# A change to a kernel

A Trainium2 kernel in raw Bass. Each change is traced through the code before it is run; then its result is given, and at the end why.

## The inputs

The reference program's inputs, by name, type and shape:

~~~text
x: float32 [4, 512, 128]
ctx_1024: float32 [4, 77, 128]
itok_BxS_0_255: int32 [4, 512]
mask_BxSxS2_if1: int32 [4, 512, 77]
mask_BxS2_bk0: bool [4, 77]
mask_SxS2_bk1: bool [512, 77]
L0_xattn_Wq: float32 [128, 128]
L0_xattn_bq: float32 [128]
L0_xattn_Wk: float32 [128, 128]
L0_xattn_bk: float32 [128]
L0_xattn_Wv: float32 [128, 128]
L0_xattn_bv: float32 [128]
L0_ffn_ln_g: float32 [128]
L0_ffn_ln_b: float32 [128]
L0_ffn_attn_w: float32 [128, 128]
L0_ffn_attn_b: float32 [128]
L0_ffn_gate_w: float32 [128, 8]
L0_ffn_w1: float32 [8, 128, 512]
L0_ffn_b1: float32 [8, 512]
L0_ffn_w2: float32 [8, 512, 128]
L0_ffn_b2: float32 [8, 128]
L0_ffn_next_w: float32 [128, 128]
L0_ffn_next_b: float32 [128]
L1_xattn_Wqkv: float32 [128, 384]
L1_xattn_bqkv: float32 [384]
L1_xattn_Wo: float32 [128, 128]
L1_xattn_bo: float32 [128]
L1_ffn_gate_w: float32 [8, 128]
L1_ffn_gate_proj_w: float32 [8, 256, 128]
L1_ffn_up_proj_w: float32 [8, 256, 128]
L1_ffn_down_proj_w: float32 [8, 128, 256]
L2_xattn_Wq: float32 [128, 128]
L2_xattn_bq: float32 [128]
L2_xattn_Wk: float32 [128, 128]
L2_xattn_bk: float32 [128]
L2_xattn_Wv: float32 [128, 128]
L2_xattn_bv: float32 [128]
L2_xattn_Wo: float32 [128, 128]
L2_xattn_bo: float32 [128]
L2_ffn_weight_q: int8 [128, 128]
L2_ffn_weight_scale: float32 [128]
L2_ffn_bias: float32 [128]
L3_xattn_Wqkv: float32 [4, 384, 128]
L3_xattn_bqkv: float32 [4, 384]
L3_xattn_Wo: float32 [4, 128, 128]
L3_xattn_bo: float32 [4, 128]
L3_xattn_Wq_c: float32 [4, 128, 128]
L3_xattn_Wkv_c: float32 [4, 256, 128]
L3_xattn_Wo_c: float32 [4, 128, 128]
L3_xattn_Wg: float32 [4, 512, 128]
L3_xattn_Wu: float32 [4, 512, 128]
L3_xattn_Wd: float32 [4, 128, 512]
L3_xattn_n1: float32 [4, 128]
L3_xattn_n2: float32 [4, 128]
L3_xattn_n3: float32 [4, 128]
L3_xattn_nf: float32 [128]
L3_ffn_router_w: float32 [128, 8]
L3_ffn_router_b: float32 [8]
L3_ffn_expert_w: float32 [8, 128, 128]
L3_ffn_expert_b: float32 [8, 128]
~~~

## The kernel

This version passes the check below. Parts that the changes do not touch are left out, as marked.

~~~python
import numpy as np
import concourse.bass as bass
from concourse import mybir
from contextlib import ExitStack
from itertools import zip_longest
P = 128
B, S, D = 4, 512, 128
NI = S // P
NT = B * NI
SC = 77
SK = SC + SC % 2
MASK_W = (SC + 3) // 4
G, HG, HR = 4, 4, 32
# ... lines 14 to 37 left out
ROW_W = 4 * P + E8
U_WK, U_WQ, U_WV, U_WO, U_BQ, U_BV, U_BO, U_W = 0, 512, 640, 768, 896, 1024, 1152, 1280
L_QKV, L_WO, L_BQKV, L_BO, L_ATT = 0, 384, 512, 896, 1024
# ... lines 41 to 46 left out
        self.idle, self.full, self.slots, self.holds, self.earlier = {}, {}, {}, {}, {}
# ... lines 48 to 65 left out
    def slot(self, ring, tile):
        if tile not in self.slots:
            if not self.idle[ring]:
                self.idle[ring].append(self.slots[self.full[ring].pop(0)][1])
            at = self.idle[ring].pop(0)
            self.earlier[tile] = self.holds.get((ring, at))
            self.holds[ring, at] = tile
            self.slots[tile] = ring, at
            self.full[ring].append(tile)
        return self.slots[tile][1]
    def freed(self, ring, tile):
        self.slot(ring, tile)
        return ("free", self.earlier[tile]) if self.earlier[tile] else None
class Marks:
    def __init__(self, table, engine):
        self.table, self.engine = table, engine
        self.known, self.latest = {}, None
    def made(self, name, *events):
        name = f"{self.engine}_{name}"
        self.latest = (name, self.table.step(name, 1, events))
        return self.table.sem(name), 1
    def landed(self, name, *events):
        self.table.step(name, 16, events)
        return self.table.sem(name), 16
    def own(self):
        return {self.latest[0]: self.latest[1]} if self.latest else {}
    def need(self, *events):
        out = {}
        for ev in events:
            if ev is None:
                continue
            for name, n in (ev if isinstance(ev, dict) else self.table.value.get(ev, {})).items():
                if self.known.get(name, 0) < n:
                    out[name] = max(n, out.get(name, 0))
        self.known.update(out)
        return [(self.table.sem(name), n) for name, n in out.items()]
class Rehearsal:
    def then_inc(self, *a):
        return self
# ... lines 105 to 121 left out
def beside(*phases):
    return [sum((part or [] for part in row), []) for row in zip_longest(*phases)]
UNITS = [
# ... lines 125 to 134 left out
def cross_steps(n):
    u = UNITS[n]
    def prepare(b):
        s = [[("stats", "u", n, b)]] if u["first"] else []
        s += [([("apply", "u", n, b)] if u["first"] else []) + [("kv_project", n, b)], [("kv_cut", n, b)],
              [("kv_spread", n, b, 0)], [("kv_spread", n, b, 2)] + ([("turn", "u", n, b)] if u["first"] else []),
              [("q_project", n, b)], [("q_cut", n, b)]]
        return s
    def scores(b):
        s = [[("q_turn", n, b, 0)]]
        for g in range(G):
            for half in range(2):
                s.append([("max", n, b, g, half)] + ([("q_full", n, b, g - 1)] if half and g else [])
                         + ([("q_turn", n, b, 1)] if g == 0 and half else []))
        return s
    def attend(b):
        tiles = [[("logits", n, b, k // 2, k % 2)] for k in range(2 * G)]
        tiles[2].insert(0, ("q_full", n, b, G - 1))
        tiles[3] += [("values", n, b, 0)]
        tiles[5] += [("values", n, b, 1)]
        tiles[6] += [("o_out", "u", n, b, 0)]
        tiles[7] += [("values", n, b, 2), ("o_turn", "u", n, b, 0)]
        return tiles + [[("o_norm", "u", n, b, 0)], [("values", n, b, 3)]]
    def finish(b):
        s = [[("o_out", "u", n, b, 1)], [("o_turn", "u", n, b, 1)], [("o_norm", "u", n, b, 1)], []]
        if u["proj"]:
# ... lines 161 to 167 stand in the diff
    for row, step in placed:
        rows[row].append(step)
    return rows
def self_steps(l):
# ... lines 172 to 204 stand in the diff
    first = [[[[("stats", "f0", 0, b)], [("apply", "f0", 0, b), ("stats", "f0", 1, b)], [("apply", "f0", 1, b)], [], [],
               [("turn", "f0", 0, b)], [("turn", "f0", 1, b)], [("f0_attn", b)]],
              [[("f0_hidden", b, i)] for i in range(NI)],
              [[("f0_down", b)], [], [("f0_next", b)]]] for b in range(B)]
    first[1][0] = beside(first[1][0], [[("masks1",)], [], [], [("mask_turn", "l1")]])
# ... lines 210 to 212 left out
    items = [[[[("f1_hidden", b, x, c)] for c in range(2)], [[("f1_down", b, x, i)] for i in range(2)],
              [[("f1_add", b, x)]]] for b in range(B) for x in range(E8)]
    items[0][0] = beside(items[0][0], [[("choose", k)] for k in range(3)])
    items[1][0] = beside(items[1][0], [[("admit", k)] for k in range(3)], [[("extras",)]])
    every += items + cross_steps(3)
    items = [[[[("stats", "f2", 0, b)], [("apply", "f2", 0, b), ("quantise", b)], [], [], [("turn", "f2", 0, b)]],
              [[("f2_matmul", b)]], [[("stats", "in", 0, b)], [("apply", "in", 0, b)]]] for b in range(B)]
    items[0][0] = beside(items[0][0], [[("clear",)]])
    every += items
    for l in range(NL):
        project, rotate, items = self_steps(l)
# ... lines 224 to 263 left out
def build(nc, io):
    F32, BF, I32, FR = mybir.dt.float32, mybir.dt.bfloat16, mybir.dt.int32, mybir.dt.float32r
    U8, I8 = mybir.dt.uint8, mybir.dt.int8
    ALU, ACT, AX = mybir.AluOpType, mybir.ActivationFunctionType, mybir.AxisListType
    ORDER = program_order()
    with ExitStack() as ctx:
        T = Table(nc, ctx)
        def sb(name, shape, dt=F32):
            return ctx.enter_context(nc.sbuf_tensor(name, shape, dt))
        def bufs(ring, n, make):
            T.ring(ring, n)
            return [make(i) for i in range(n)]
        A = sb("A", [P, 8192])
        w1 = A[:, 0:4096].rearrange("p (e f) -> p e f", e=E8)
        w2 = A[:, 4096:8192].rearrange("p (e c d) -> p e c d", e=E8, c=4)
        gate1 = A[:, 0:2048].rearrange("p (e h) -> p e h", e=E8)
# ... lines 280 to 288 stand in the diff
        x = sb("x", [P, NT, D])
        hT = sb("hT", [P, B, S])
        hn = bufs("hn", 2, lambda n: sb(f"hn{n}", [P, NI, D]))
# ... lines 292 to 298 stand in the diff
        bias_q_raw = sb("bias_q", [P, NT * SK // 2])
        bias_k_raw = sb("bias_k", [P, B * S // 2])
        bias_q = bias_q_raw[:, :].bitcast(BF).rearrange("p (t k) -> p t k", t=NT)
        bias_k = bias_k_raw[:, :].bitcast(BF).rearrange("p (b s) -> p b s", b=B)
        k_extra = bias_q_raw[:, 0:G * SK].rearrange("p (g k) -> p g k", g=G)
        qkv = sb("qkv", [P, NI, 3 * D])
        rope_b = sb("rope_b", [P, NI * 2 * D])
        cst = sb("cst", [P, CONST_W])
        ident_b = sb("ident_b", [P, P], BF)
        causal_b = sb("causal_b", [P, P], BF)
        cumul_b = sb("cumul_b", [P, 2 * P], BF)
        vec = sb("vec", [P, VEC_W])
        rows = sb("rows", [P, ROW_W])
# ... lines 312 to 314 left out
        ctxT = sb("ctxT", [P, B, SK])
        expert_b = sb("expert_b", [E8, D])
        wq8_words = sb("wq8", [P, D // 4], I32)
        wqb = sb("wqb", [P, D], BF)
        moments = bufs("moments", 3, lambda n: sb(f"moments{n}", [P, NI * 9]))
        rstd = bufs("rstd", 3, lambda n: sb(f"rstd{n}", [P, NI]))
        f2x = bufs("f2x", 2, lambda n: sb(f"f2x{n}", [P, 2 * NI + S // 2]))
# ... lines 322 to 328 stand in the diff
        acc = bufs("acc", 2, lambda n: ps(f"acc{n}", [P, S]))
        def const(name):
            a, w = CONST_COLS[name]
            return cst[:, a:a + w]
        ident = const("ident")
# ... lines 334 to 377 left out
        def sync(e):
            m = Marks(T, "sp")
            need, landed = m.need, m.landed
# ... lines 381 to 419 left out
            def f0_down(b):
                if b == B - 1:
                    for w in need(("f0_down", b)):
                        e.wait_ge(*w)
                    for dst, name in ((gate1, "gate1"), (up1, "up1"), (down1, "down1")):
                        e.dma_start(dst, io[name]).then_inc(*landed("load_experts1", ("experts1",)))
            def masks1():
# ... lines 427 to 429 left out
                e.dma_start(am_w, io["attn_mask"].rearrange("(i p) k -> p i k", p=P)).then_inc(*landed("load_masks1"))
                e.dma_start(pm_w, io["pad_mask"].partition_broadcast(P)).then_inc(*landed("load_masks1", ("masks1",)))
            def extras():
                for w in need(("values", 2, B - 1, G - 1)):
                    e.wait_ge(*w)
                e.dma_start(k_extra, io["k_extra"]).then_inc(*landed("load_extras", ("extras",)))
            def masks3(k):
                if k == 0:
# ... lines 438 to 440 left out
                    e.dma_start(seg_i, io["seg"]).then_inc(*landed("load_segments", ("segments",)))
            def out_project(kind, k, b):
                if kind == "s" and b == B - 1 and k + 1 < NL:
                    attention_weights(k + 1)
                elif kind == "s" and b == B - 1:
                    T.slot("att_w", ("att_w", NL))
                    for w in need(T.freed("att_w", ("att_w", NL))):
                        e.wait_ge(*w)
                    e.dma_start(att_w[:, 0:E8 * D], io["expert_w"]).then_inc(*landed("load_experts3", ("experts3",)))
# ... lines 450 to 470 stand in the diff
                yield
            for b in range(B):
# ... lines 473 to 475 left out
        def tensor(e):
            m = Marks(T, "pe")
# ... lines 478 to 484 stand in the diff
                for b in range(B):
                    tile = ("mask_turn", name, b)
                    s = wide[T.slot("wide", tile)]
                    for w in need(T.freed("wide", tile), ("mask_q", name)):
# ... lines 489 to 494 left out
                s = wide[T.slot("wide", tile)]
                ring, held = norm_of(kind, k, b)[4]
                src = hn[T.slot(ring, held)]
                for w in need(T.freed("wide", tile), ("quantised", b) if kind == "f2" else ("applied", kind, k, b)):
# ... lines 499 to 505 left out
                s = wide[T.slot("wide", tile)]
                for w in need(T.freed("wide", tile), ("unit", n)):
# ... lines 508 to 514 left out
                s = wide[T.slot("wide", tile)]
                for w in need(T.freed("wide", tile), ("turned", "u", n if UNITS[n]["first"] else n - 1, b)):
# ... lines 517 to 527 left out
            def q_turn(n, b, pair):
                tile, qt = ("q_turn", n, b, pair), cut_queries(("qt", n, b))
                s = wide[T.slot("wide", tile)]
                for w in need(T.freed("wide", tile), ("q_high", n, b), ("q_twin", n, b)):
# ... lines 532 to 541 left out
            def scores_max(n, b, g, half):
                masked, tile = UNITS[n]["masked"], ("max", n, b, g, half)
                s = wide[T.slot("wide", tile)]
                q = q_g[T.slot("q_g", ("q_g", n, b, g // 2))][:, g % 2, :]
                for w in need(T.freed("wide", tile)):
                    e.wait_ge(*w)
                for tt in range(2):
                    t = 2 * half + tt
                    bank = s[:, S * tt:S * tt + HG * SK].rearrange("p (i k) -> p i k", i=HG)
# ... lines 551 to 557 left out
                i_mm.then_inc(*made("scores", tile))
            def logits(n, b, g, hp):
                masked, tile = UNITS[n]["masked"], ("logits", n, b, g, hp)
                s = wide[T.slot("wide", tile)]
                q = q_g[T.slot("q_g", ("q_g", n, b, g // 2))][:, g % 2, :]
                for w in need(T.freed("wide", tile), ("mask_k", masked) if masked else None):
                    e.wait_ge(*w)
                for ii in range(2):
                    i = 2 * hp + ii
                    bank = s[0:SC, S * ii:S * ii + S]
                    if masked:
                        mm(bank, ident_b[0:SC, 0:SC], bias_k[0:SC, b, :], stop=False)
                    if ii == 0:
                        for w in need(("q_filled", n, b, g)):
                            e.wait_ge(*w)
                    i_mm = mm(bank, kx[:, i, g, SK * b:SK * b + SC], q[:, :], start=not masked)
                i_mm.then_inc(*made("logits", tile, *([("free", ("q_g", n, b, g // 2))] if hp and g % 2 else [])))
            def values(n, b, g):
                tile = ("o", "u", n, b, g // 2)
                a = acc[T.slot("acc", tile)]
                if g % 2 == 0:
                    for w in need(T.freed("acc", tile)):
                        e.wait_ge(*w)
                for w in need(("prob", n, b, g, 0), ("prob", n, b, g, 1)):
                    e.wait_ge(*w)
                for i in range(HG):
                    p = prob[T.slot("prob", ("prob", n, b, g, i // 2))]
                    at0 = head_at(g, i)
                    i_mm = mm(a[HR * i:HR * i + HR, :], vx[0:SC, b, at0:at0 + HR], p[0:SC, S * (i % 2):S * (i % 2) + S],
                              start=g % 2 == 0, stop=g % 2 == 1)
                i_mm.then_inc(*made("values", ("values", n, b, g), ("free", ("prob", n, b, g, 0)),
                                    ("free", ("prob", n, b, g, 1)), *([tile] if g % 2 else [])))
            def o_turn(kind, k, b, g):
                tile = ("o_turn", kind, k, b, g)
                s, src = wide[T.slot("wide", tile)], oT[T.slot("oT", ("oT", kind, k, b, g))]
                for w in need(T.freed("wide", tile), ("oT", kind, k, b, g)):
# ... lines 594 to 596 left out
                i_mm.then_inc(*made("o_turn", tile, ("free", ("oT", kind, k, b, g))))
            def out_turn(kind, k, b):
                tile = ("out_turn", kind, k, b)
                s, src = wide[T.slot("wide", tile)], o_tok[T.slot("o_tok", ("o_tok", kind, k, b))]
                for w in need(T.freed("wide", tile), ("o_norm", kind, k, b, G // 2 - 1)):
# ... lines 602 to 606 left out
                tile, held = ("out_project", kind, k, b), ("oT", kind, k, b, "out")
                s, src = wide[T.slot("wide", tile)], oT[T.slot("oT", held)]
# ... lines 609 to 612 left out
                for w in need(T.freed("wide", tile), held):
# ... lines 614 to 620 left out
                s, t = wide[T.slot("wide", tile)], prob[T.slot("prob", held)]
                for w in need(T.freed("wide", tile), ("turned", "f0", 1, b)):
# ... lines 623 to 626 left out
                s = wide[T.slot("wide", tile)]
                for w in need(T.freed("wide", tile), ("experts0",), ("f0_hT", b)):
# ... lines 629 to 634 left out
                s, h = wide[T.slot("wide", tile)], hid[T.slot("hid", held)]
                for w in need(T.freed("wide", tile), ("f0_gelu", b)):
# ... lines 637 to 645 left out
                s, y2 = wide[T.slot("wide", tile)], prob[T.slot("prob", ("f0_out", b))]
                for w in need(T.freed("wide", tile), ("f0_biased", b)):
# ... lines 648 to 653 left out
                s = wide[T.slot("wide", tile)]
                for w in need(T.freed("wide", tile), ("turned", "g1", 0, b)):
# ... lines 656 to 668 left out
                s = wide[T.slot("wide", tile)]
                for w in need(T.freed("wide", tile), ("experts1",), ("turned", "g1", 0, b)):
# ... lines 671 to 687 left out
                s = wide[T.slot("wide", tile)]
                qb = f2x[T.slot("f2x", ("f2", b))][:, 2 * NI:].bitcast(BF)
                for w in need(T.freed("wide", tile), ("turned", "f2", 0, b)):
# ... lines 691 to 696 left out
                s, wt = wide[T.slot("wide", tile)], att_w
                for w in need(T.freed("wide", tile), ("att_w", l), ("turned", "s", l, b)):
# ... lines 699 to 703 left out
            def qk_turn(l, b, g):
                tile = ("sqk_turn", l, b, g)
                s = wide[T.slot("wide", tile)]
                for w in need(T.freed("wide", tile), ("sq_cut", l, b), ("sk_cut", l, b)):
                    e.wait_ge(*w)
                turn_queries(s[:, 0:S], cut_queries(("sqt", l, b)), g)
# ... lines 710 to 725 stand in the diff
                for w in need(T.freed("acc", tile), ("smax_in", l, b, g)):
                    e.wait_ge(*w)
                turn_queries(a, cut_queries(("sqt", l, b)), g).then_inc(
                    *made("q_turn", tile, *([("free", ("sqt", l, b))] if g == G - 1 else [])))
            def self_logits(l, b, g, j, h0):
                tile = ("slogits", l, b, g, j, h0)
                s, qk = wide[T.slot("wide", tile)], q_g[T.slot("q_g", ("sq", l, b, g))]
                for w in need(T.freed("wide", tile), ("sq_filled", l, b, g)):
                    e.wait_ge(*w)
                for jj in (j,) if j < 2 else (2, 3):
                    for i in (h0, h0 + 1):
                        r, at0 = slice(HR * i, HR * i + HR), S * (i - h0) + (S // 2 if jj == 3 else 0)
                        i_mm = mm(s[:, at0:at0 + S - P * jj], qk[r, 1, P * jj:P * jj + P], qk[r, 0, P * jj:S])
                ends = [("free", ("sq", l, b, g))] if (j, h0) == (2, 2) else []
                i_mm.then_inc(*made("logits", tile, *ends))
            def self_values(l, b, g, j):
# ... lines 742 to 749 left out
                for i in range(HG):
# ... lines 751 to 755 left out
                    at1 = pitch * (i % 2) + at_key
                    p = prob[T.slot("prob", pb)][:, at1:at1 + S - P * j]
                    at0 = head_at(g, i)
# ... lines 759 to 761 left out
                    ends += [tile] + ([("free", ("vs", l, b))] if g == G - 1 else [])
# ... lines 763 to 765 left out
                s, wt = wide[T.slot("wide", tile)], ffn_w
                for w in need(T.freed("wide", tile), ("ffn_w", l), ("turned", "f3", l, b)):
# ... lines 768 to 815 left out
                        s = wide[T.slot("wide", tile)]
                        for w in need(T.freed("wide", tile) if half == 0 else None, ("experts3",)):
# ... lines 818 to 820 left out
            do = dict(mask_turn=mask_turn, turn=turn, kv_project=kv_project, q_project=q_project, q_turn=q_turn,
                      q_full=q_full, max=scores_max, logits=logits, values=values, o_turn=o_turn, out_turn=out_turn,
                      out_project=out_project, f0_attn=f0_attn, f0_hidden=f0_hidden, f0_down=f0_down, f0_next=f0_next,
# ... lines 824 to 831 left out
        def vector(e):
# ... lines 833 to 838 left out
            for i in range(HG):
                for g in range(G):
                    e.tensor_copy(kx[:, i, g, :], small[:, 0:1].broadcast_to([P, B * SK])).then_inc(*made("begin"))
            for w in need(("const",)):
                e.wait_ge(*w)
            e.tensor_copy(ident_b[:, :], ident).then_inc(*made("begin"))
            e.tensor_copy(causal_b[:, :], const("causal")).then_inc(*made("begin"))
            e.tensor_copy(cumul_b[:, 0:P], const("cumul")).then_inc(*made("begin"))
            e.memset(cumul_b[:, P:2 * P], 1.0).then_inc(*made("begin"))
            for w in need(("small",)):
                e.wait_ge(*w)
            e.tensor_copy(wqb[:, :], wq8_words[:, :].bitcast(I8)).then_inc(*made("begin"))
# ... lines 851 to 857 stand in the diff
            yield
            def stats(kind, k, b):
# ... lines 860 to 937 left out
            def kv_spread(n, b, i0):
# ... lines 939 to 941 left out
                for i in (i0, i0 + 1):
                    r = slice(HR * i, HR * i + HR)
                    e.scalar_tensor_tensor(out=kx[r, i, :, SK * b:SK * b + SK], in0=high[r],
                                           scalar=const("pick")[r, 1:2], in1=whole[r], op0=ALU.mult,
                                           op1=ALU.add).then_inc(*made("kv", *([("kv", n, b)] if i == HG - 1 else [])))
            def q_project(n, b):
# ... lines 948 to 951 left out
                e.tensor_tensor(qkv[:, :, 0:D], by_tile(s[:, 0:S]),
                                wt[:, U_BQ:U_BQ + D].unsqueeze(1).broadcast_to([P, NI, D]), ALU.add).then_inc(
                    *made("q", ("free", ("q_project", n, b)), *ends))
            def q_cut(n, b):
                dh = UNITS[n]["dh"]
                qt = cut_queries(("qt", n, b))
                src = qkv[:, :, 0:D].rearrange("p t (h r) -> p t h r", r=dh)[:, :, 0:16, :]
                for w in need(own(), T.freed("hid", ("qt", n, b))):
                    e.wait_ge(*w)
                high = qt[:, :, :, 0:dh]
                high_part(high, src).then_inc(*made("q", ("q_top", n, b)))
                for w in need(own()):
                    e.wait_ge(*w)
# ... lines 965 to 971 stand in the diff
                for w in need(own()):
                    e.wait_ge(*w)
                return e.tensor_tensor(v[:, :, :, MROW + 1], top, v[:, :, :, MROW], ALU.subtract)
            def scores_max(n, b, g, half):
                tile = ("max", n, b, g, half)
                s = wide[T.slot("wide", tile)]
# ... lines 978 to 981 left out
                e.tensor_reduce(maxima[g % 2][:, 2 * half:2 * half + 2, :], v, AX.X, ALU.max, negate=True).then_inc(
                    *made("max", ("free", tile)))
                if half == 1:
                    fill_maxima(cut_queries(("qt", n, b)), g).then_inc(*made("max_in", ("max_in", n, b, g)))
            def o_norm(kind, k, b, g):
                dh = UNITS[k]["dh"] if kind == "u" else 8
                tile, held = ("o_turn", kind, k, b, g), ("o_tok", kind, k, b)
                s, ot = wide[T.slot("wide", tile)], o_tok[T.slot("o_tok", held)]
# ... lines 990 to 999 left out
            def out_project(kind, k, b):
# ... lines 1001 to 1210 left out
                    e.tensor_copy(seg, seg_i).then_inc(*made("mask"))
                    for w in need(own()):
                        e.wait_ge(*w)
                    e.tensor_scalar(seg_lo, seg, -float(LOOKBACK), None, ALU.add).then_inc(*made("mask"))
# ... lines 1215 to 1224 left out
                    e.tensor_tensor(late, late, bq, ALU.max).then_inc(*made("mask"))
# ... lines 1226 to 1230 left out
            def qkv_project(l, b, half):
# ... lines 1232 to 1234 left out
                bias = wt[:, L_BQKV:L_BQKV + 3 * D].unsqueeze(1).broadcast_to([P, 2, 3 * D])
# ... lines 1236 to 1247 left out
            def cut_q(l, b):
                qt, src = cut_queries(("sqt", l, b)), rot[:, :, 0:16, :]
                for w in need(own(), T.freed("hid", ("sqt", l, b)), ("rotated", l, b)):
                    e.wait_ge(*w)
                high_part(qt[:, :, :, 0:PART], src).then_inc(*made("cut", ("sq_top", l, b)))
                for w in need(own()):
                    e.wait_ge(*w)
                e.tensor_tensor(qt[:, :, :, 2 * PART:3 * PART], src, qt[:, :, :, 0:PART], ALU.subtract).then_inc(
                    *made("cut", ("sq_cut", l, b)))
            def cut_k(l, b):
# ... lines 1258 to 1262 left out
                for w in need(own()):
                    e.wait_ge(*w)
                e.tensor_tensor(k_tok[:, :, :, PART:2 * PART], src, k_tok[:, :, :, 0:PART], ALU.subtract).then_inc(
# ... lines 1266 to 1285 stand in the diff
                for w in need(("f3_silu", l, b, c)):
                    e.wait_ge(*w)
                e.tensor_tensor(h[:, c, :], s[:, S:2 * S], h[:, c, :], ALU.mult).then_inc(
                    *made("f3_mul", ("f3_mul", l, b, c), ("free", ("f3_hidden", l, b, c))))
            def f3_add(l, b):
# ... lines 1291 to 1295 left out
            def m_route(b):
# ... lines 1297 to 1299 left out
                e.tensor_tensor(lg, acc[T.slot("acc", ("m_route", b))][:, 0:NI * E8].rearrange("p (i e) -> p i e", e=E8),
                                rows[:, R_RB:R_RB + E8].unsqueeze(1).broadcast_to([P, NI, E8]), ALU.add).then_inc(
# ... lines 1302 to 1333 left out
            do = dict(stats=stats, apply=apply, kv_project=kv_project, kv_cut=kv_cut, kv_spread=kv_spread,
# ... lines 1335 to 1338 left out
                      causal_max=causal_max, f3_hidden=f3_hidden, f3_add=f3_add, m_route=m_route, m_softmax=m_softmax,
# ... lines 1340 to 1342 left out
                    do[kind](*at)
                yield
# ... lines 1345 to 1355 stand in the diff
            def copy(out, src):
                return e.activation(out, src, ACT.Copy, bias=0.0, scale=1.0)
# ... lines 1358 to 1361 left out
                    s = wide[T.slot("wide", tile)]
                    for w in need(tile, ("values", after, B - 1, G - 1) if after is not None else None):
# ... lines 1364 to 1366 left out
            def turn(kind, k, b):
                tile, ends = ("turn", kind, k, b), []
                s = wide[T.slot("wide", tile)][:, 0:S]
                if kind == "f0":
                    held = ("f0_in", b)
                    t = prob[T.slot("prob", held)]
                    for w in need(tile, T.freed("prob", held) if k == 0 else None):
# ... lines 1374 to 1376 left out
                    else:
                        i_op = e.activation(t[:, S:2 * S], s, ACT.Identity, bias=vec[:, V_LNB:V_LNB + 1],
                                            scale=vec[:, V_LNG:V_LNG + 1])
# ... lines 1380 to 1383 left out
                else:
                    at0 = V_N1 + k if kind == "s" else V_N3 + k if kind == "f3" else V_N2 + k - 4 if k >= 4 else None
# ... lines 1386 to 1392 left out
                s = wide[T.slot("wide", tile)]
# ... lines 1394 to 1403 left out
            def logits(n, b, g, hp):
                tile, pb = ("logits", n, b, g, hp), ("prob", n, b, g, hp)
                s, p = wide[T.slot("wide", tile)], prob[T.slot("prob", pb)]
                for w in need(tile, T.freed("prob", pb)):
                    e.wait_ge(*w)
                e.activation(p[0:SC, :], s[0:SC, :], ACT.Exp, bias=0.0, scale=1.0).then_inc(
                    *made("exp", pb, ("free", tile)))
            def o_out(kind, k, b, g):
# ... lines 1412 to 1415 left out
            def out_turn(kind, k, b):
# ... lines 1417 to 1449 left out
            def qk_turn(l, b, g):
                tile, held = ("sqk_turn", l, b, g), ("sq", l, b, g)
                s = wide[T.slot("wide", tile)]
                for w in need(tile, T.freed("q_g", held)):
                    e.wait_ge(*w)
                copy(q_g[T.slot("q_g", held)][:, :, :].rearrange("p g s -> p (g s)"), s[:, :]).then_inc(
                    *made("q", ("sqk_copied", l, b, g), ("free", tile)))
# ... lines 1457 to 1462 left out
            def self_logits(l, b, g, j, h0):
                tile, pb = ("slogits", l, b, g, j, h0), ("sprob", l, b, g, j, h0)
                s, p = wide[T.slot("wide", tile)], prob[T.slot("prob", pb)]
                n, pitch = self_tile(j)
# ... lines 1467 to 1478 left out
            def m_softmax(b):
# ... lines 1480 to 1482 left out
                e.activation(pv, pv, ACT.Exp, bias=0.0, scale=1.0).then_inc(*made("exp", ("m_exp", b)))
# ... lines 1484 to 1488 left out
            do = dict(mask_turn=mask_turn, turn=turn, q_turn=q_turn, q_full=q_full, logits=logits, o_out=o_out,
                      out_turn=out_turn, f0_hidden=f0_hidden, f0_next=f0_next, choose=choose, f1_hidden=f1_hidden,
                      qk_turn=qk_turn, self_full=self_full, self_logits=self_logits, f3_hidden=f3_hidden,
# ... lines 1492 to 1496 left out
        def gpsimd(e):
            m = Marks(T, "pool")
            need, made, own = m.need, m.made, m.own
            e.memset(small[:, 0:1], 0.0).then_inc(*made("begin", ("blank",)))
            e.memset(vx[:, :, :], 0.0).then_inc(*made("begin"))
            for w in need(own()):
                e.wait_ge(*w)
            for b in range(B):
                e.memset(heads_of(vx[:, b, :])[:, :, :, VSUM], 1.0).then_inc(*made("begin"))
# ... lines 1506 to 1512 stand in the diff
                mo, held = moments[T.slot("moments", ("moments", kind, k, b))], ("rstd", kind, k, b)
                for w in need(own(), ("variance", kind, k, b), T.freed("rstd", held)):
                    e.wait_ge(*w)
                e.tensor_tensor(rstd[T.slot("rstd", held)][:, :], mo[:, 8 * NI:9 * NI], const("minus_half"),
                                ALU.pow).then_inc(*made("rstd", held))
            def q_cut(n, b):
                dh, qt = UNITS[n]["dh"], cut_queries(("qt", n, b))
                for w in need(own(), T.freed("hid", ("qt", n, b))):
                    e.wait_ge(*w)
                e.memset(qt[:, :, :, MROW:HR], 0.0).then_inc(*made("q"))
                for w in need(own(), ("q_top", n, b)):
                    e.wait_ge(*w)
                e.tensor_copy(qt[:, :, :, PART:PART + dh], qt[:, :, :, 0:dh]).then_inc(*made("q", ("q_twin", n, b)))
                if UNITS[n]["alibi"]:
                    for w in need(own()):
                        e.wait_ge(*w)
                    e.memset(qt[:, :, :, KROW:KROW + 1], 1.0).then_inc(*made("q"))
                    e.tensor_copy(qt[:, :, :, QROW], const("position").unsqueeze(2).broadcast_to([P, NI, 16])).then_inc(
                        *made("q", ("q_twin", n, b)))
            def out_project(kind, k, b):
                if kind == "u" and not UNITS[k]["bias_o"]:
                    return
                if kind == "u":
                    stream, v = UNITS[k]["stream"], UNITS[k]["v"] + 1
                    bias = unit_w[T.slot("unit_w", ("unit_w", k))][:, U_BO:U_BO + P]
                else:
                    stream, v = "y", 3 * k + 1
                    bias = att_w[:, L_BO:L_BO + P]
# ... lines 1541 to 1544 left out
                e.tensor_tensor(dst, dst, bias.unsqueeze(1).broadcast_to([P, NI, D]), ALU.add).then_inc(
# ... lines 1546 to 1552 left out
            def f0_next(b):
                dst, y2 = tiles(x, b), prob[T.slot("prob", ("f0_out", b))]
                for w in need(own(), ("f0_after", b)):
                    e.wait_ge(*w)
                e.tensor_tensor(dst, dst, by_tile(y2[:, S:2 * S]), ALU.add).then_inc(
                    *made("out", ("x", 2, b), ("free", ("f0_out", b))))
            def clear():
# ... lines 1560 to 1565 stand in the diff
                for buf in v_self:
                    for t in range(NI):
                        e.memset(heads_of(buf[:, t, :])[:, :, :, VSUM], 1.0).then_inc(*made("clear", ("cleared",)))
# ... lines 1569 to 1574 left out
            def masks3(k):
                if k == 0:
                    for w in need(own(), ("values", 3, B - 1, G - 1), ("kv", 3, B - 1)):
                        e.wait_ge(*w)
                    e.memset(bias_q[:, :, :], 0.0).then_inc(*made("mask", ("mask_cleared", "l3")))
            def rotate(l, b, k):
                qk = qkv[:, :, 0:2 * D].rearrange("p t (h r) -> p t h r", r=8)
                cs = const("cos").rearrange("p (t r) -> p t r", t=NI)
                sn = const("sin").rearrange("p (t r) -> p t r", t=NI)
                if k < 2:
                    before = ("sk_cut", l, b - 1) if b else ("kv", 3 + l, B - 1)
                    to, other = slice(4 * k, 4 * k + 4), slice(4 - 4 * k, 8 - 4 * k)
                    for w in need(("qkv_added", l, b, 0), ("qkv_added", l, b, 1), before):
                        e.wait_ge(*w)
                    e.tensor_tensor(rot[:, :, :, to], qk[:, :, :, other],
                                    sn[:, :, to].unsqueeze(2).broadcast_to([P, NI, 32, 4]), ALU.mult).then_inc(*made("rope"))
                elif k < 4:
                    t = slice(2 * k - 4, 2 * k - 2)
                    for w in need(own()):
                        e.wait_ge(*w)
                    e.tensor_tensor(qk[:, t], qk[:, t], cs[:, t].unsqueeze(2).broadcast_to([P, 2, 32, 8]),
                                    ALU.mult).then_inc(*made("rope"))
                else:
                    t = slice(2 * k - 8, 2 * k - 6)
                    for w in need(own()):
                        e.wait_ge(*w)
                    e.tensor_tensor(rot[:, t], rot[:, t], qk[:, t], ALU.add).then_inc(
                        *made("rope", *([("rotated", l, b)] if k == 5 else [])))
            def cut_q(l, b):
                qt = cut_queries(("sqt", l, b))
# ... lines 1605 to 1610 left out
            def cut_k(l, b):
# ... lines 1612 to 1789 left out
~~~

## The check

Each version is built for the chip and then run in the instruction-level simulator with its race detector on. The run must end, and the outputs must be finite and agree with the reference within bounds. A version can fail by a data race, a semaphore race, a deadlock, NaN or inf, wrong values, a read of memory that it has not written, or a refusal by the build. The simulator fills memory that was never written with NaN and refuses most reads of bytes that still belong to an earlier tile.

## Change 1, to the kernel above

~~~diff
--- before.py
+++ after.py
@@ -161,7 +161,7 @@
             return s + [[("out_turn", "u", n, b)], [("out_project", "u", n, b)], [("unit_end", n, b)]]
         return s + [[("add_o", n, b), ("unit_end", n, b)]]
     return [[prepare(b), scores(b), attend(b), finish(b)] for b in range(B)]
-CAUSAL_TILES = [[(1, 0), (1, 1)], [(0, 0), (2, 2)], [(2, 0), (2, 1)], [(3, 0), (3, 1)], [(3, 2), (3, 3)]]
+CAUSAL_TILES = [((0, 1), (1,)), ((2, 3), (1,)), ((0, 1), (2, 0)), ((2, 3), (2, 0)), ((0, 1), (3,)), ((2, 3), (3,))]
 SELF_ROWS = 10
 def in_rows(*placed):
     rows = [[] for _ in range(SELF_ROWS)]
@@ -172,33 +172,40 @@
     def project_in(b):
         return in_rows((0, ("stats", "s", l, b)), (2, ("apply", "s", l, b)), (4, ("turn", "s", l, b)),
                        (6, ("qkv", l, b, 0)), (8, ("qkv", l, b, 1)))
-    def rotate(b):
-        return in_rows(*[(row, ("rotate", l, b, k)) for k, row in enumerate((0, 1, 2, 3, 5, 6))])
+    def rotate(b, part):
+        return in_rows(*[(row, ("rotate", l, b, 3 * part + k)) for k, row in enumerate((1, 4, 7))])
     def prepare(b, g):
         if (b, g) == (0, 0):
             return in_rows((0, ("cut_q", l, b)), (1, ("cut_k", l, b)), (5, ("qk_turn", l, b, g)))
-        rows = in_rows((2 if g else 3, ("qk_turn", l, b, g)))
-        if g == 2 and b + 1 < B:
-            rows = beside(rows, project_in(b + 1))
-        elif g == 3 and b + 1 < B:
-            rows = beside(rows, rotate(b + 1), in_rows((8, ("cut_q", l, b + 1)), (9, ("cut_k", l, b + 1))))
+        rows = in_rows((8, ("qk_turn", l, b, g)))
+        if g == 0:
+            return beside(rows, in_rows((1, ("cut_q", l, b)), (3, ("cut_k", l, b))))
+        if b + 1 < B:
+            rows = beside(rows, project_in(b + 1) if g == 1 else rotate(b + 1, g - 2))
         return rows
     def scores(b, g):
-        return in_rows(*[(row, ("causal_max", l, b, g, k)) for k, row in enumerate((0, 1, 4, 6, 8))])
+        return in_rows(*[(row, ("causal_max", l, b, g, k)) for k, row in enumerate((0, 1, 2, 4, 5, 6))])
     def attend(b, g):
-        logits, values = (lambda j, h0: ("self_logits", l, b, g, j, h0)), (lambda j: ("self_values", l, b, g, j))
-        return in_rows((1, ("self_full", l, b, g)), (3, logits(0, 0)), (3, logits(0, 2)), (5, logits(1, 0)),
-                       (5, logits(1, 2)), (6, values(0)), (7, logits(2, 0)), (7, logits(2, 2)), (8, values(1)),
-                       (9, values(2)))
+        logits = lambda j, h0: ("self_logits", l, b, g, j, h0)
+        return in_rows((0, ("self_full", l, b, g)), (3, logits(0, 2)), (5, logits(0, 0)), (6, logits(1, 2)),
+                       (8, ("self_values", l, b, g, 0)), (8, logits(1, 0)))
     def finish(b, g):
-        s = [(1, ("self_values", l, b, g, 3))]
+        logits, values = (lambda h0: ("self_logits", l, b, g, 2, h0)), (lambda j: ("self_values", l, b, g, j))
+        s = [(0, logits(2)), (1, logits(0)), (1, values(1)), (3, values(2)), (4, values(3))]
+        if (b, g) == (B - 1, G - 1):
+            s = [(0, logits(2)), (0, logits(0)), (1, values(1)), (2, values(2)), (2, values(3))]
+            s += [(2, ("o_out", "s", l, b, 1)), (4, ("o_turn", "s", l, b, 1)), (4, ("o_norm", "s", l, b, 1))]
+            return in_rows(*s, (5, ("out_turn", "s", l, b)), (7, ("out_project", "s", l, b)))
         if g % 2:
-            s += [(2, ("o_out", "s", l, b, g // 2)), (4, ("o_turn", "s", l, b, g // 2)), (5, ("o_norm", "s", l, b, g // 2))]
+            s += [(5, ("o_out", "s", l, b, g // 2)), (7, ("o_turn", "s", l, b, g // 2)), (7, ("o_norm", "s", l, b, g // 2))]
         if g == G - 1:
-            s += [(7, ("out_turn", "s", l, b)), (9, ("out_project", "s", l, b))]
+            s += [(9, ("out_turn", "s", l, b))]
         return in_rows(*s)
-    items = [[prepare(b, g), scores(b, g), attend(b, g), finish(b, g)] for b in range(B) for g in range(G)]
-    return project_in(0), [rotate(0)], items
+    def project_out(b):
+        return in_rows((1, ("out_project", "s", l, b)))
+    items = [[prepare(b, g), scores(b, g), attend(b, g), finish(b, g)] + ([project_out(b)] if g == G - 1 and b + 1 < B else [])
+             for b in range(B) for g in range(G)]
+    return project_in(0), [in_rows(*[(row, ("rotate", l, 0, row)) for row in range(6)])], items
 def program_order():
     every = cross_steps(0) + [[[]]]
     every[1][0] = beside(every[1][0], [[], [], [], [("mask_turn", "l0")]])
@@ -280,9 +287,9 @@
         up1 = A[:, 2048:4096].rearrange("p (e h) -> p e h", e=E8)
         down1 = A[:, 4096:6144].rearrange("p (e c d) -> p e c d", e=E8, c=2)
         k_tok = A[:, 0:2048].rearrange("p (t h r) -> p t h r", t=NI, h=16)
-        v_self = bufs("v_self", 2, lambda n: A[:, 1536 * n + 2048:1536 * n + 3584].rearrange("p (t c) -> p t c", t=NI))
         y = A[:, 6144:8192].rearrange("p (t d) -> p t d", t=NT)
-        k_self = bufs("k_self", 2, lambda n: sb(f"k_self{n}", [P, HG, S], FR))
+        v_self = bufs("v_self", 3, lambda n: (A[:, 1536 * n + 2048:1536 * n + 3584] if n < 2 else sb("v_third", [P, 1536])[:, :])
+                      .rearrange("p (t c) -> p t c", t=NI))
         unit_w = bufs("unit_w", 2, lambda n: sb(f"unit_w{n}", [P, U_W]))
         att_w = bufs("att_w", 1, lambda n: sb("att_w", [P, L_ATT]))[0]
         ffn_w = bufs("ffn_w", 1, lambda n: sb("ffn_w", [P, L_FFN]))[0]
@@ -292,7 +299,7 @@
         kx = sb("kx", [P, HG, G, B * SK], FR)
         vx = sb("vx", [P, B, 8 * VPAIR])
         q_g = bufs("q_g", 4, lambda n: sb(f"q_g{n}", [P, 2, S], FR))
-        prob = bufs("prob", 4, lambda n: sb(f"prob{n}", [P, 2 * S]))
+        prob = bufs("prob", 6, lambda n: sb(f"prob{n}", [P, 2 * S]))
         oT = bufs("oT", 2, lambda n: sb(f"oT{n}", [P, S]))
         o_tok = bufs("o_tok", 2, lambda n: sb(f"o_tok{n}", [P, NI, D]))
         hid = bufs("hid", 2, lambda n: sb(f"hid{n}", [P, 4, S]))
@@ -322,7 +329,7 @@
         recip = sb("recip", [P, NI * 2 * HG])
         comb = sb("comb", [P, NT, E8])
         small = sb("small", [P, 16])
-        maxima = [sb(f"maxima{n}", [P, NI + 2, HG]) for n in range(2)]
+        maxima = [sb(f"maxima{n}", [P, NI, HG]) for n in range(2)]
         def ps(name, shape):
             return ctx.enter_context(nc.psum_tensor(name, shape, F32))
         wide = bufs("wide", 3, lambda n: ps(f"wide{n}", [P, 2 * S]))
@@ -450,21 +457,13 @@
             def f3_add(l, b):
                 if b == B - 1 and l + 1 < NL:
                     ffn_weights(l + 1)
-            def qk_turn(l, b, g):
-                qk, kk = q_g[T.slot("q_g", ("sq", l, b, g))], k_self[T.slot("k_self", ("sk", l, b, g))]
-                for w in need(("sqk_copied", l, b, g), T.freed("k_self", ("sk", l, b, g))):
-                    e.wait_ge(*w)
-                for i in range(HG):
-                    r = slice(HR * i, HR * i + HR)
-                    e.dma_start(kk[r, i, :].bitcast(F32), qk[r, 1, :].bitcast(F32)).then_inc(
-                        *landed(f"spread{T.slot('k_self', ('sk', l, b, g))}", *([("sk_spread", l, b, g)] if i == HG - 1 else [])))
             def m_store(b):
                 for w in need(("x", 10, b)):
                     e.wait_ge(*w)
                 e.dma_start(io["out"][b].rearrange("(i p) d -> p i d", p=P), tiles(x, b)).then_inc(
                     *landed(f"out{b}", ("stored", b)))
             do = dict(unit_end=unit_end, f0_down=f0_down, masks1=masks1, extras=extras, masks3=masks3,
-                      out_project=out_project, f3_add=f3_add, qk_turn=qk_turn, m_store=m_store)
+                      out_project=out_project, f3_add=f3_add, m_store=m_store)
             for kind, *at in ORDER:
                 if kind in do:
                     do[kind](*at)
@@ -478,7 +477,7 @@
             need, made = m.need, m.made
             def mm(out, lhsT, rhs, start=True, stop=True, turn=False):
                 return e.matmul(out, lhsT, rhs, start=start, stop=stop, is_transpose=turn)
-            for w in need(("const",), ("small",), ("begun", "act"), ("begun", "dve"), ("begun", "pool")):
+            for w in need(("const",), ("small",), ("begun", "dve"), ("begun", "pool")):
                 e.wait_ge(*w)
             yield
             def mask_turn(name):
@@ -710,16 +709,22 @@
                 turn_queries(s[:, S:2 * S], k_tok, g).then_inc(*made("q_turn", tile))
             def causal_max(l, b, g, k):
                 tile = ("smax", l, b, g, k)
-                s = wide[T.slot("wide", tile)]
-                q, kk = q_g[T.slot("q_g", ("sq", l, b, g))][:, 0, :], k_self[T.slot("k_self", ("sk", l, b, g))]
-                for w in need(T.freed("wide", tile), ("sqk_copied", l, b, g), ("sk_spread", l, b, g)):
-                    e.wait_ge(*w)
-                for c, (t, j) in enumerate(CAUSAL_TILES[k]):
-                    bank = s[:, S * c:S * c + S].rearrange("p (i k) -> p i k", i=HG)
-                    i_mm = mm(bank, q[:, P * t:P * t + P], kk[:, :, P * j:P * j + P], stop=t != j)
-                    if t == j:
-                        i_mm = mm(bank, ident_b[:, :], causal_b[:, :].unsqueeze(1).broadcast_to([P, HG, P]), start=False)
-                i_mm.then_inc(*made("scores", tile, *([("free", ("sk", l, b, g))] if k == len(CAUSAL_TILES) - 1 else [])))
+                s, qk = wide[T.slot("wide", tile)], q_g[T.slot("q_g", ("sq", l, b, g))]
+                heads_in, blocks = CAUSAL_TILES[k]
+                for w in need(T.freed("wide", tile), ("sqk_copied", l, b, g)):
+                    e.wait_ge(*w)
+                at0 = 0
+                for t in blocks:
+                    for n, i in enumerate(heads_in):
+                        r, at1 = slice(HR * i, HR * i + HR), S * n + at0
+                        mm(s[:, at1:at1 + P * t + P], qk[r, 0, P * t:P * t + P], qk[r, 1, 0:P * t + P],
+                           start=t == blocks[0], stop=False)
+                    at0 += P * t + P
+                for c in range(2):
+                    bank = s[:, S * c:S * c + S].rearrange("p (i k) -> p i k", i=NI)
+                    i_mm = mm(bank[:, blocks[0]:blocks[0] + len(blocks), :], ident_b[:, :],
+                              causal_b[:, :].unsqueeze(1).broadcast_to([P, len(blocks), P]), start=False)
+                i_mm.then_inc(*made("scores", tile))
             def self_full(l, b, g):
                 tile = ("sq_full", l, b, g)
                 a = acc[T.slot("acc", tile)]
@@ -851,7 +856,7 @@
             for n in range(8):
                 e.tensor_scalar(ubs[:, n, :], ub[:, n, :], const("kscale4" if n in (1, 2) else "kscale8"), None,
                                 ALU.mult).then_inc(*made("begin", ("begun", "dve")))
-            for w in need(own(), ("begun", "act"), ("begun", "pool"), ("mask",)):
+            for w in need(own(), ("begun", "pool"), ("mask",)):
                 e.wait_ge(*w)
             e.tensor_scalar(bias_q[:, :, 0:SC], mask_raw, 0.0, NEG, ALU.is_equal, ALU.mult).then_inc(
                 *made("mask", ("mask_q", "l0"), ("free", raw0)))
@@ -965,7 +970,7 @@
                 e.tensor_tensor(qt[:, :, :, 2 * PART:2 * PART + dh], src, high, ALU.subtract).then_inc(
                     *made("q", ("q_high", n, b)))
             def fill_maxima(qt, g):
-                v, top = qt[:, :, HG * g:HG * g + HG, :], maxima[g % 2][:, 0:NI, :]
+                v, top = qt[:, :, HG * g:HG * g + HG, :], maxima[g % 2][:, :, :]
                 for w in need(own()):
                     e.wait_ge(*w)
                 high_part(v[:, :, :, MROW], top).then_inc(*made("max_in"))
@@ -1266,20 +1271,17 @@
                     *made("cut", ("sk_cut", l, b)))
             def causal_max(l, b, g, k):
                 tile, top = ("smax", l, b, g, k), maxima[g % 2]
-                s = wide[T.slot("wide", tile)][:, :]
+                s = wide[T.slot("wide", tile)]
+                heads_in, blocks = CAUSAL_TILES[k]
+                h, at0 = slice(heads_in[0], heads_in[-1] + 1), 0
+                v = s[:, :].rearrange("p (i k) -> p i k", i=2)
                 for w in need(tile):
                     e.wait_ge(*w)
-                if k == 1:
-                    e.tensor_reduce(top[:, 0:3:2, :], s.rearrange("p (c i k) -> p c i k", c=2, i=HG), AX.X, ALU.max,
-                                    negate=True).then_inc(*made("max", ("free", tile)))
-                else:
-                    at0 = {0: 1, 2: 4, 3: 3, 4: 5}[k]
-                    e.tensor_reduce(top[:, at0, :], s.rearrange("p (c i k) -> p i c k", c=2, i=HG), AX.XY, ALU.max,
-                                    negate=True).then_inc(*made("max", ("free", tile)))
-                if k == 4:
-                    for w in need(own()):
-                        e.wait_ge(*w)
-                    e.tensor_tensor(top[:, 2:4, :], top[:, 2:4, :], top[:, 4:6, :], ALU.min).then_inc(*made("max_in"))
+                for t in blocks:
+                    e.tensor_reduce(top[:, t, h], v[:, :, at0:at0 + P * t + P], AX.X, ALU.max, negate=True).then_inc(
+                        *made("max", *([("free", tile)] if t == blocks[-1] else [])))
+                    at0 += P * t + P
+                if k == len(CAUSAL_TILES) - 1:
                     fill_maxima(cut_queries(("sqt", l, b)), g).then_inc(*made("max_in", ("smax_in", l, b, g)))
             def f3_hidden(l, b, c):
                 s, h = wide[T.slot("wide", ("f3_hidden", l, b, c))], hid[T.slot("hid", ("f3_hid", l, b))]
@@ -1345,11 +1347,6 @@
         def scalar(e):
             m = Marks(T, "act")
             need, made = m.need, m.made
-            for w in need(("blank",)):
-                e.wait_ge(*w)
-            for n in range(2 * HG):
-                e.activation(k_self[n // HG][:, n % HG, :], small[:, 0:1].broadcast_to([P, S]), ACT.Copy, bias=0.0,
-                             scale=1.0).then_inc(*made("begin", ("begun", "act")))
             for w in need(("const",), ("small",), ("begun", "dve"), ("begun", "pool")):
                 e.wait_ge(*w)
             yield
@@ -1506,7 +1503,7 @@
             for buf in o_tok:
                 e.memset(buf[:, :, :], 0.0).then_inc(*made("begin"))
             e.memset(bias_q[:, :, :], 0.0).then_inc(*made("begin", ("begun", "pool")))
-            for w in need(("const",), ("small",), ("begun", "act"), ("begun", "dve")):
+            for w in need(("const",), ("small",), ("begun", "dve")):
                 e.wait_ge(*w)
             yield
             def stats(kind, k, b):
@@ -1560,6 +1557,7 @@
                 for w in need(own(), ("f1_down", B - 1, E8 - 1)):
                     e.wait_ge(*w)
                 e.memset(A[:, 0:5120], 0.0).then_inc(*made("clear"))
+                e.memset(v_self[2], 0.0).then_inc(*made("clear"))
                 for w in need(own()):
                     e.wait_ge(*w)
                 e.memset(k_tok[:, :, :, MROW:MROW + 2], 1.0).then_inc(*made("clear"))
~~~

### Trace

1. Inventory.
- `CAUSAL_TILES`: six (heads, blocks) pairs instead of five lists of (t, j).
- `self_steps`: new rows for rotate, qk_turn, causal_max, logits, values, o_out; `project_out` becomes a fifth phase.
- Buffers: `k_self` removed, `v_self` 3 slots with `v_third`, `prob` 4 to 6, `maxima` [P, NI, HG].
- sync `qk_turn` and its spread DMAs removed.
- PE, DVE, ACT and Pool drop `("begun", "act")`; ACT drops the `k_self` fill.
- PE and DVE `causal_max` rewritten.
- `fill_maxima` reads all of `maxima`.
- Pool `clear` adds a memset of `v_self[2]`.

2. Which columns does each causal tile write? First trip, k=0, heads (0,1), blocks (1,): t=1, width 256. Head 0 goes to s[:, 0:256] and head 1 to s[:, 512:768], one bank each. The mask covers `bank[:, 1:2, :]`, columns 128..255, the diagonal block of t=1.
Middle trip, k=2, blocks (2,0): t=2 fills columns 0..383 and t=0 fills 384..511. The mask covers indices 2:4, columns 256..511, exactly both diagonals.
Last trip, k=5, blocks (3,), heads (2,3): width 512, mask index 3:4. Every t in 0..3 is made for both head pairs.

3. Is the accumulation right at t=0, which has `start=False`? The t=2 matmul in that bank starts and clears the bits of the whole bank. The Trainium skill's PSUM page says a matmul without the first flag overwrites where the bit is clear, so t=0 overwrites. The mask then finds bits set and adds. Off-diagonal columns never see a stop flag of their own, but the same page says that flag has no observable effect on hardware.

4. Can two row tiles meet in one bank? Head 0 uses rows 0..31 and only bank 0; head 1 uses rows 32..63 and only bank 1. For (2,3) the same holds with rows 64..95 and 96..127. The mask matmul uses all 128 rows. `self_logits` already has 32-row FR operands with 128-column stationaries, so the operand form is one the kernel builds. No two different 32-row tiles of one causal tile share a bank.

5. Are the maxima complete? DVE views s as [P, 2, 512] and reduces `v[:, :, at0:at0 + P*t + P]` into `top[:, t, h]`, shape [P, 2]. For k=2 it reads 0:384 into t=2, then 384:512 into t=0; `("free", tile)` rides the second increment, whose count on the same semaphore includes the first. After k=5 all 16 entries are written. The old MIN merge is unnecessary because each t is reduced whole. `fill_maxima` begins with `need(own())`, covering the last reduction.

6. Does q or k differ from what the DMA spread supplied? The removed code copied `qk[r, 1, :]` into a block of `kk`; the new matmul reads `qk[r, 1, ...]` directly against `qk[r, 0, ...]`. PE waits `("sqk_copied", l, b, g)`, made by ACT's copy of both halves. The product is the same per head, without the zero blocks.

7. Does dropping `begun act` lose a fence? ACT's begin instructions only filled `k_self`, which has no printed reader left. `need` yields nothing for an event never made, so a leftover reference would not hang. Reads of `small[:, 0:1]` only become fewer.

8. The free of `q_g`. PE `self_logits` still has `ends = [("free", ("sq", l, b, g))] if (j, h0) == (2, 2) else []`, while finish now places `logits(2)` in row 0 and `logits(0)` in row 1. So the slot is declared free while the (2, 0) matmuls still have to read it. Can ACT's next copy land first? For item i, allocation is at step i row 8 and the free at step i+3 row 0. Where an item i+3 follows in the layer, the earliest possible later writer, its `qk_turn`, is at row 8. ACT waits `need(tile, T.freed("q_g", held))`, and the tile is PE's `sqk_turn`, issued after the (2, 0) matmuls of row 1. The TensorE page says matmuls complete in program order, so that tile's semaphore implies the late reads finished. In the final item both logits are in row 0; the next writers of the last items' slots are the cross unit's `q_turn`s, which come later on PE. The misplaced free is covered.

9. Does `self_full` overwrite q early? Its PE turn waits `("smax_in", l, b, g)`, made after the sixth reduction, whose scores follow all causal matmuls. ACT's write lines are left out, though it is unchanged in role.

10. `prob` by hand. Item i: (0,2) row 3, (0,0) row 5, (1,2) row 6, (1,0) row 8, then step +1: (2,2) row 0, (2,0) row 1. That is six allocations. values(0) at row 8 precedes the seventh request, next step row 3; values(1) at row 1 precedes row 6; values(2) and (3) end by row 4, before the following row 0. Six slots suffice. The wait lines in `self_values` are left out, so whether they depend on the h0 order cannot be read.

11. `acc`: the output tile opens at values(0) of an even g, row 8 of step i+2. The odd g closes it at row 4 of step i+4, and `o_out` reads it at row 5. The next pair opens at row 8 of that step. One slot remains for each `sq_full` at row 0. The hidden part of the table decides how freed slots return; the old placement held an output tile across a `sq_full` in the same way.

12. `v_self`: project_in(b) runs at step 4b-3, values end at 4b+6. The write for b+2 at 4b+5 would need a third slot, and it has one; b+3 writes at 4b+9. `v_third` is 1536 words, memset to 0, then `need(own())`, then the VSUM loop over all buffers makes `("cleared",)`. Its padding and ones are therefore initialised.

13. `hid`: sqt(b) is freed at step 4b+5 row 0, and sqt(b+2) is requested at 4b+8. `k_tok`: the last turn of b is at 4b+3 row 8 and cut_k(b+1) at 4b+4 row 3. Rotation parts give k=0..2 and 3..5, after both qkv halves. out_turn of b is row 9 of 4b+6 and its project row 1 of 4b+7; the last b keeps both in finish, rows 5 and 7. No operation is dropped or doubled.

14. Space: `k_self` frees 16 KiB per partition; `prob` adds 8 KiB and `v_third` 6 KiB. The total shrinks.

15. Weighing: no printed line leads to a certain fault. The riskiest new access is the (2, 0) read after the slot's free, closed by `need(tile, T.freed("q_g", held))` with PE's ordered completion. Remaining doubt lies in hidden waits of `self_values` and in slot reuse. The forecast is a pass.

Verdict before the run: it passes the check (chance of passing: 77 in 100).

### Result

The version passed the check. It also gave the right result on a Trainium2 chip.

## Why change 1 passed

A near version failed with a data race:

~~~text
PsumBankConflict: PSUM bank conflict (core 0): PE WRITE(wide1) and the earlier PE WRITE(wide1) both use PSUM bank 2, partitions 0-31, and nothing orders them: the earlier instruction is PE instruction #2759 and engine PE is only synchronized with PE instructions through #2758. PSUM collision: two Tensor Engine matmuls from different row tiles (stationary operands at SBUF partitions 0 and 32, tiling mode 32x128) write the same PSUM bank quadrant (partitions 0-127 and 0-127) without ordering. The PE array runs different row tiles of one tiling mode concurrently; on trn2 this is NRT error 1004 (PSUM_COLLISION) at 4 or more fp32 columns per matmul and silently wrong sums at 1-2 columns.
[cut]
~~~

From that version to this one (the hunks that bear on the fault; 4 others are left out):

~~~diff
--- before.py
+++ after.py
@@ -162,5 +162,5 @@
         return s + [[("add_o", n, b), ("unit_end", n, b)]]
     return [[prepare(b), scores(b), attend(b), finish(b)] for b in range(B)]
-CAUSAL_TILES = [((0, 1, 2, 3), (1,)), ((0, 1), (2, 0)), ((2, 3), (2, 0)), ((0, 1), (3,)), ((2, 3), (3,))]
+CAUSAL_TILES = [((0, 1), (1,)), ((2, 3), (1,)), ((0, 1), (2, 0)), ((2, 3), (2, 0)), ((0, 1), (3,)), ((2, 3), (3,))]
 SELF_ROWS = 10
 def in_rows(*placed):
@@ -708,5 +712,4 @@
                 s, qk = wide[T.slot("wide", tile)], q_g[T.slot("q_g", ("sq", l, b, g))]
                 heads_in, blocks = CAUSAL_TILES[k]
-                pitch = 2 * S // len(heads_in)
                 for w in need(T.freed("wide", tile), ("sqk_copied", l, b, g)):
                     e.wait_ge(*w)
@@ -714,12 +717,12 @@
                 for t in blocks:
                     for n, i in enumerate(heads_in):
-                        r, at1 = slice(HR * i, HR * i + HR), pitch * n + at0
-                        mm(s[:, at1:at1 + P * t + P], qk[r, 0, P * t:P * t + P], qk[r, 1, 0:P * t + P], stop=False)
+                        r, at1 = slice(HR * i, HR * i + HR), S * n + at0
+                        mm(s[:, at1:at1 + P * t + P], qk[r, 0, P * t:P * t + P], qk[r, 1, 0:P * t + P],
+                           start=t == blocks[0], stop=False)
                     at0 += P * t + P
                 for c in range(2):
                     bank = s[:, S * c:S * c + S].rearrange("p (i k) -> p i k", i=NI)
-                    corners = {(1,): bank[:, 1:4:2, :], (2, 0): bank[:, 2:4, :], (3,): bank[:, 3:4, :]}[blocks]
-                    n = {(1,): 2, (2, 0): 2, (3,): 1}[blocks]
-                    i_mm = mm(corners, ident_b[:, :], causal_b[:, :].unsqueeze(1).broadcast_to([P, n, P]), start=False)
+                    i_mm = mm(bank[:, blocks[0]:blocks[0] + len(blocks), :], ident_b[:, :],
+                              causal_b[:, :].unsqueeze(1).broadcast_to([P, len(blocks), P]), start=False)
                 i_mm.then_inc(*made("scores", tile))
             def self_full(l, b, g):
~~~

The likeliest break was PE `causal_max`, where 32-row matmuls of different heads fill one `wide` tile. Row tiles may run concurrently. The PSUM skill page and the message agree that two of them must not write one bank unordered.

Here every `CAUSAL_TILES` entry names two heads, and `r, at1 = slice(HR * i, HR * i + HR), S * n + at0` puts them 512 fp32 apart, one bank each. Blocks fill at most 512 columns (384+128, or 512), so neither head leaves its bank.

The near version had `((0, 1, 2, 3), (1,))` with `pitch = 2 * S // len(heads_in)`, which is 256. Head 0 (partition 0) took columns 0..255 and head 1 (partition 32) took 256..511 of one bank. The message names exactly this: PE writes to wide1, bank 2, stationary partitions 0 and 32. Its (2, 0) and (3,) entries had pitch 512, so the four-head tile is the cause.

A second differing line is `start=t == blocks[0]`. By the PSUM page, starting again at t=0 would clear the bits of t=2, and the mask matmul would overwrite that diagonal instead of adding. The cut message does not show this effect (not run).

The trace in hindsight. Step 4 decided it, with step 3 closing the accumulation.

Step 1, "PE, DVE, ACT and Pool drop `("begun", "act")`", is true but joins two things: PE, DVE and Pool drop their wait on the event, while ACT drops the `k_self` fill that made it. ACT keeps its later wait list and also loses its wait on `("blank",)`, which step 1 does not list.

Step 9, "the sixth reduction", is false: `smax_in` follows the sixth tile, but the reductions number 1+1+2+2+1+1 = 8. Neither changes the finding.

Steps 9, 10 and 11 lean on left-out lines: ACT's `self_full`, the waits of `self_values`, and how freed slots return. The simulator pass settles those doubts for this program in the simulator; the chip run gave right values.

To carry over. When per-head matmuls on 32-row slices are packed into shared PSUM tiles, compute each head's bank from its pitch, and check that different row tiles never write one bank unordered and that, where a later matmul adds onto the blocks, only the first block in a bank starts accumulation.
